# A change to a kernel

A Trainium2 kernel in raw Bass. Each change is traced through the code before it is run; then its result is given, and at the end why.

## The inputs

From the reference program:

~~~python
kernel_name = 'mk_xattn_seq_d2_seqx_r4_96d7f4'
~~~

The reference program's inputs, by name, type and shape:

~~~text
x: float32 [8, 256, 512]
ctx_2048: float32 [8, 256, 512]
L0_xattn_theta_w: float32 [128, 256]
L0_xattn_theta_b: float32 [128]
L0_xattn_phi_w: float32 [128, 256]
L0_xattn_phi_b: float32 [128]
L0_xattn_g_w: float32 [128, 256]
L0_xattn_g_b: float32 [128]
L0_xattn_w_w: float32 [256, 128]
L0_xattn_w_b: float32 [256]
L0_xattn_bn_gamma: float32 [256]
L0_xattn_bn_beta: float32 [256]
L0_xattn_bn_mean: float32 [256]
L0_xattn_bn_var: float32 [256]
L1_xattn_ln1_w: float32 [512]
L1_xattn_ln1_b: float32 [512]
L1_xattn_ln2_w: float32 [512]
L1_xattn_ln2_b: float32 [512]
L1_xattn_maa_x: float32 [512]
L1_xattn_maa_w: float32 [512]
L1_xattn_maa_k: float32 [512]
L1_xattn_maa_v: float32 [512]
L1_xattn_maa_r: float32 [512]
L1_xattn_maa_g: float32 [512]
L1_xattn_maa_w1: float32 [512, 160]
L1_xattn_maa_w2: float32 [5, 32, 512]
L1_xattn_time_decay: float32 [512]
L1_xattn_decay_w1: float32 [512, 64]
L1_xattn_decay_w2: float32 [64, 512]
L1_xattn_faaaa: float32 [32, 16, 1]
L1_xattn_Wr: float32 [512, 512]
L1_xattn_Wk: float32 [512, 512]
L1_xattn_Wv: float32 [512, 512]
L1_xattn_Wg: float32 [512, 512]
L1_xattn_Wo: float32 [512, 512]
L1_xattn_gn_w: float32 [512]
L1_xattn_gn_b: float32 [512]
L1_xattn_fmaa_k: float32 [512]
L1_xattn_fmaa_r: float32 [512]
L1_xattn_fWk: float32 [512, 512]
L1_xattn_fWr: float32 [512, 512]
L1_xattn_fWv: float32 [512, 512]
~~~

## The kernel

This version passes the check below. Parts that the changes do not touch are left out, as marked.

~~~python
from contextlib import ExitStack
import concourse.bass as bass
from concourse import mybir
from concourse.alu_op_type import AluOpType as ALU
ACT = mybir.ActivationFunctionType
F32 = mybir.dt.float32
AX = mybir.AxisListType
P = 128
EPS = 1e-5
S = 16
CHANNEL_VECTORS = ["ln1_w", "ln1_b", "ln2_w", "ln2_b", "maa_x", "maa_w", "maa_k", "maa_v", "maa_r", "maa_g",
                   "time_decay", "faaaa", "gn_w", "gn_b", "fmaa_k", "fmaa_r"]
BN_VECTORS = ["w_b", "bn_gamma", "bn_beta", "bn_mean", "bn_var"]
SQUARE = ["Wk", "Wv", "Wr", "Wg", "Wo", "fWk", "fWr", "fWv"]
def build_xattn_rwkv(nc, x_d, ctx_d, shift_d, s0_d, chan_d, bnv_d, theta_b_d, pgb_d, thetaT_d, pgT_d, ww_d,
                     maa_w1_d, maa_w2_d, dec_w1_d, low_w_d, square_d, ident_d, ones16_d, half_d, out_d):
    B, L, C = x_d.shape
    CT = C // P
    TT = L // P
    F = CT * L
    H = F // 2
    CI = P
    G = P // S
    DM, DD = 32, 64
    CHUNK = 512
    INTRA = [1, 2, 4, 8]
    LAST_OF = {1: 0, 2: 1, 4: 2, 8: 4}
    NB = P // S
    NSLOT = L // S
    MIXES = ["w", "k", "v", "r", "g"]
    SLOT_OF = {"w": 0, "k": 1, "v": 2, "r": 0, "g": 1}
    VISITS = [1, 2, 4, 8, 8]
    N_VISITS = len(VISITS)
    N_WEIGHED = [2, CT, CT, CT, CT]
    N_PRODS = [0, 2, CT, CT, CT]
    N_RED = 2 + 3 * CT
    AHEAD = [1, 2, 3]
    with ExitStack() as ctx:
        def sb(name, shape):
            return ctx.enter_context(nc.sbuf_tensor(name, shape, F32))
        def ps(name, shape):
            return ctx.enter_context(nc.psum_tensor(name, shape, F32))
        def sem(name):
            return ctx.enter_context(nc.semaphore(name))
# ... lines 45 to 50 left out
        wwT = sb("wwT", [P, L])
        maa_w1 = sb("maa_w1", [P, CT, 5 * DM])
        maa_w2 = sb("maa_w2", [P, C])
        low_w = sb("low_w", [P, C])
# ... lines 55 to 67 left out
        ctx_t = sb("ctx_t", [P, TT, C])
        zbuf = sb("zbuf", [P, F])
        theta = sb("theta", [P, C])
        att = sb("att", [P, CI])
# ... lines 72 to 79 left out
        tmix2 = sb("tmix2", [P, L])
        tmix_g = sb("tmix_g", [P, L])
        dec = sb("dec", [P, L])
        xmix = sb("xmix", [P, 3, CT, L])
        W = sb("W", [P, F])
        K = sb("K", [P, F])
        RA = sb("RA", [P, F])
# ... lines 87 to 94 left out
        RP = sb("RP", [P, CT, 2, L])
# ... lines 96 to 107 left out
        CHPA = ps("CHPA", [P, 2048])
        PB = ps("PB", [P, 1024])
        PC = ps("PC", [P, 1024])
        CH, PA = CHPA[:, 0:1024], CHPA[:, 1024:2048]
        x1_rows = nc.dram_tensor("x1_rows", [B, P, TT * C], F32, kind="Internal").ap()
        ww = tmix[:].rearrange("p (t c) -> p t c", t=TT)
        wv_mean = yred[:, 0:CT * C // S]
        D = [prod[:, 2 + ct // 2, (ct % 2) * L:(ct % 2 + 1) * L] for ct in range(CT)]
        MIX_ROWS = [[(m, maa_w2, tmix), ((m + 2) % 4, maa_w2, tmix2)] for m in range(4)]
        MIX_ROWS += [[(2, low_w, tmix_g), (3, low_w, tmix_g)]]
        MIX_COL = [[0, 1, 2, 3]] * 4 + [[0, 1, 0, 1]]
        rr = xc[:].rearrange("p c t -> p (c t)")[:, 0:F]
        krow = prod[:, 0:TT]
        U = av[:].rearrange("p two (c k) -> p (two c) k", c=CT // 2)
        squares = prod[:, 0:TT]
        s0_mean = hvar[:].rearrange("p t h -> p (t h)")[:, 0:B * CT]
        def vec(name, ct):
            i = CHANNEL_VECTORS.index(name)
            return chan[:, i, ct:ct + 1]
        def cols(t):
            return t.rearrange("p (c t) -> p c t", c=CT)
# ... lines 129 to 139 left out
        x1_mm, x1_ready, bn1_stat, bn1_aggr, rstd1_ready, z1_ready, z1_turned, xa_ready = (
            sem(n) for n in ["x1_mm", "x1_ready", "bn1_stat", "bn1_aggr", "rstd1_ready", "z1_ready", "z1_turned",
                             "xa_ready"])
        sx_ready, xxx_ready, rank_mm, tmix_ready = (sem(n) for n in ["sx_ready", "xxx_ready", "rank_mm", "tmix_ready"])
        mix_mm, mix_scaled, mix_ready = (sem(n) for n in ["mix_mm", "mix_scaled", "mix_ready"])
        dec_mm, dec2_mm, k_mm, v_mm, r_mm, g_mm = (sem(n) for n in ["dec_mm", "dec2_mm", "k_mm", "v_mm", "r_mm", "g_mm"])
# ... lines 146 to 168 left out
        def ahead(s):
            return s in AHEAD
        def layer1(s):
            if ahead(s):
                return PC, sqb, first_a[:, 0:C], first_a[:, C:C + CI], first_a[:, C + CI:C + CI + L], x_a
            return PA, zbuf, theta, att, wa, x
        def kept(s):
            if ahead(s):
                return x1_ahead, 16 * (AHEAD.index(s) + 1)
            return x1_kept, 16 * (1 + sum(1 for b in range(s) if not ahead(b)))
        def weighed(u, v):
            return sum(N_WEIGHED) * u + sum(N_WEIGHED[0:v])
        def pool_prods(u, h):
            return sum(N_PRODS) * u + sum(n for n, level in zip(N_PRODS, VISITS) if level <= h)
        def pairs(t, h, lo, n, odd):
            return t[:, lo:lo + n].rearrange("p (n two h) -> p n two h", two=2, h=h)[:, :, odd, :]
        def by_pair(ap, h):
            return ap.rearrange("p (n i j) -> p n i j", i=h, j=h)
        def part_of_visit(v, ct):
            h = VISITS[v]
            return ct * L + (v - VISITS.index(h)) * P, (P if h == 8 else L)
        def halves(t, h, odd):
            return t.rearrange("p (n two h) -> p n two h", two=2, h=h)[:, :, odd, :]
        def one_apart(t, odd):
            return t[:].rearrange("p (c n two) -> p c n two", c=CT, two=2)[:, :, :, odd]
        def sums(lo, hi):
            return CHPA[:].rearrange("p (c m) -> p c m", c=CT)[:, :, lo:hi]
        def blocks_of(t, e):
            return t.rearrange("p c (n e x) -> p c n e x", e=2, x=S)[:, :, :, e, :]
        WOFF = {2: 0, 4: F // 2, 8: F // 2 + F // 4}
        def wblocks(h):
            t = W[:] if h == 1 else wprod[:, WOFF[h]:WOFF[h] + F // h]
            return t.rearrange("p (n two) -> p n two", two=2)
        def wfactor(h, odd):
            n = F // (2 * h)
            return wblocks(h)[:, :, odd:odd + 1].to_broadcast([P, n, h])
# ... lines 205 to 207 left out
            def load_ctx(s):
                if not s:
                    return
                sp.wait_ge(pg_mm, s)
                sp.dma_start(ctx_t[:], ctx_d[s].rearrange("(t p) c -> p t c", p=P)).then_inc(ctx_in, 16)
            def load_ahead_ctx(s):
                if not ahead(s):
                    return
                if s > AHEAD[0]:
                    sp.wait_ge(pg_mm, s)
                sp.dma_start(ctx_a, ctx_d[s].rearrange("(t p) c -> p t c", p=P)).then_inc(ctx_ahead, 16)
            def load_ahead_x(s):
                if not ahead(s):
                    return
                if s > AHEAD[0]:
                    sp.wait_ge(*kept(s - 1))
                sp.dma_start(x_a[:], x_d[s].rearrange("(t p) c -> p t c", p=P)).then_inc(x_ahead, 16)
# ... lines 225 to 235 left out
            def keep_x1(s):
                sp.wait_ge(x1_ready, TT * (s + 1))
                rows = layer1(s)[5]
                sp.dma_start(x1_rows[s], rows[:].rearrange("p t c -> p (t c)")).then_inc(kept(s)[0], 16)
            def bring_x1(c):
                sp.wait_ge(*kept(c))
                if c:
                    sp.wait_ge(out_stored, 16 * c)
                else:
                    sp.wait_ge(*kept(AHEAD[-1]))
                sp.dma_start(x2[:].rearrange("p t c -> p (t c)"), x1_rows[c]).then_inc(x1_back, 16)
            def store(c):
                sp.wait_ge(out_ready, TT * (c + 1))
                sp.dma_start(out_d[c].rearrange("(t p) c -> p t c", p=P), x2[:]).then_inc(out_stored, 16)
            def load_weight(n):
                sp.dma_start(sq_w[n][:], square_d[SQUARE.index(n)].rearrange("(t p) c -> p t c", p=P)).then_inc(w_sq[n], 16)
# ... lines 252 to 273 left out
                load_ahead_x(3)
                keep_x1(3)
                load_x(2)
                load_x(3)
                load_weight("fWk")
                bring_x1(0)
                load_ctx(4)
                load_x(4)
                store(0)
                bring_x1(1)
                load_ctx(5)
                keep_x1(4)
                load_x(5)
                store(1)
                bring_x1(2)
                load_ctx(6)
                keep_x1(5)
                load_x(6)
                store(2)
                bring_x1(3)
                load_ctx(7)
                keep_x1(6)
                load_x(7)
                store(3)
                bring_x1(4)
                store(4)
                bring_x1(5)
                keep_x1(7)
                store(5)
                bring_x1(6)
                store(6)
                bring_x1(7)
                store(7)
            program()
            sp.wait_ge(out_stored, 16 * B)
        @block.tensor
        def _(pe):
            def keep_warm(bank, n):
                for _ in range(n):
                    pe.matmul(bank[:, 0:L], dec[:, 0:P], dec[:], start=True, stop=True)
            def a_phi_g(s, half, *free):
                out, c_in = layer1(s)[0], ctx_a if ahead(s) else ctx_t
                if half:
                    pass
                elif ahead(s):
                    pe.wait_ge(ctx_ahead, 16 * (AHEAD.index(s) + 1))
                    if s > AHEAD[0]:
                        pe.wait_ge(x1_ready, TT * s)
                else:
                    if s == 0:
                        pe.wait_ge(const_set, 3)
                        keep_warm(CH, 4)
                    pe.wait_ge(ctx_in, kept(s)[1])
                    if s == 0:
                        pe.wait_ge(w_pg, 16)
                for f in free:
                    pe.wait_ge(*f)
                for m in [2 * half, 2 * half + 1]:
                    for kt in range(TT):
                        mm = pe.matmul(out[:, m * 256:(m + 1) * 256], c_in[:, kt, m * P:(m + 1) * P], pgT[:, kt, :],
                                       start=(kt == 0), stop=(kt == TT - 1))
                if half:
                    mm.then_inc(pg_mm, 1)
            def a_att(s, *free):
                out, pg = layer1(s)[0:2]
                pe.wait_ge(pg_ready, s + 1)
                for f in free:
                    pe.wait_ge(*f)
                for m in range(CT):
                    mm = pe.matmul(out[:, 0:CI], pg[:, m * 256 + CI:(m + 1) * 256], pg[:, m * 256:m * 256 + CI],
                                   start=(m == 0), stop=(m == CT - 1))
                mm.then_inc(att_mm, 1)
            def a_theta(s, *free):
                out, rows = layer1(s)[0], layer1(s)[5]
                if ahead(s):
                    pe.wait_ge(x_ahead, 16 * (AHEAD.index(s) + 1))
                else:
                    pe.wait_ge(x_in, 16 * (s + 1))
                pe.wait_ge(pg_ready, s + 1)
                if s == 0:
                    pe.wait_ge(w_theta, 32)
                for f in free:
                    pe.wait_ge(*f)
                for kt in range(TT):
                    mm = pe.matmul(out[:, C:2 * C], thetaT[:, kt, :], rows[:, kt, :], start=(kt == 0), stop=(kt == TT - 1))
                mm.then_inc(theta_mm, 1)
            def a_wa(s, *free):
                out, at = layer1(s)[0], layer1(s)[3]
                pe.wait_ge(att_ready, s + 1)
                for f in free:
                    pe.wait_ge(*f)
                if s == 0:
                    pe.wait_ge(wwT_ready, 1)
                pe.matmul(out[:, CI:CI + L], at[:], wwT[:], start=True, stop=True).then_inc(wa_mm, 1)
            def a_x1(s, *free):
                out, th, w = layer1(s)[0], layer1(s)[2], layer1(s)[4]
                pe.wait_ge(theta_ready, s + 1)
                for f in free:
                    pe.wait_ge(*f)
                pe.wait_ge(wa_ready, s + 1)
                for t in range(TT):
                    pe.matmul(out[:, t * C:(t + 1) * C], w[:, t * P:(t + 1) * P], th[:],
                              start=True, stop=True).then_inc(x1_mm, 1)
            def turn_rows(rows, out, signal):
                for ct in range(CT):
                    for t in range(TT):
                        mm = pe.transpose(out[:, ct * L + t * P:ct * L + (t + 1) * P],
                                          rows[:, t * C + ct * P:t * C + (ct + 1) * P], ident[:, 0:P])
                mm.then_inc(signal, 1)
            def turn_columns(columns, out, t, signal):
                for ct in range(CT):
                    mm = pe.transpose(out[:, t * C + ct * P:t * C + (ct + 1) * P],
                                      columns[:, ct * L + t * P:ct * L + (t + 1) * P], ident[:, 0:P])
                mm.then_inc(signal, 1)
            def turn_values(values, t):
                for ct in range(CT):
                    lo = 32 * ct
                    mm = pe.matmul(CH[:, t * C + ct * P:t * C + (ct + 1) * P], values[:, ct * L + t * P:ct * L + (t + 1) * P],
                                   ident[:, lo:lo + P], start=(ct == 0), stop=False, is_transpose=True, skip_group_check=True)
                return mm
            def a_turn(s, *free):
                pe.wait_ge(z1_ready, s + 1)
                for f in free:
                    pe.wait_ge(*f)
                turn_rows(zbuf, PA, z1_turned)
            def a_ranks(a):
                if a:
                    pe.wait_ge(gate_ready, 2 * a)
                else:
                    pe.wait_ge(w_mix, 16 * 4)
                for kt in range(CT):
                    pe.wait_ge(xxx_ready, CT * a + kt + 1)
                    pe.matmul(PB[:, 512:768], maa_w1[:, kt, 0:P], zbuf[:, kt * L:(kt + 1) * L],
                              start=(kt == 0), stop=(kt == CT - 1))
                for kt in range(CT):
                    for th in range(TT):
                        mm = pe.matmul(PB[DM * th:DM * (th + 1), 768:768 + P], maa_w1[:, kt, P:P + DM],
                                       zbuf[:, kt * L + th * P:kt * L + (th + 1) * P],
                                       start=(kt == 0), stop=(kt == CT - 1))
                mm.then_inc(rank_mm, 1)
            def a_mix(a, step, *free):
                for f in free:
                    pe.wait_ge(*f)
                for ct in [0, 2, 1, 3]:
                    mm = mix_columns(PA, step, ct)
                mm.then_inc(mix_mm, 1)
            def mix_columns(out, step, ct):
                g, w2, t = MIX_ROWS[step][ct // 2]
                rows = slice(DM * g, DM * (g + 1))
                return pe.matmul(out[:, ct * L:(ct + 1) * L], w2[rows, MIX_COL[step][ct] * P:(MIX_COL[step][ct] + 1) * P],
                                 t[rows], start=True, stop=True)
            def a_first_mixes(a, *free):
                pe.wait_ge(tmix_ready, 7 * (a + 1))
                for f in free:
                    pe.wait_ge(*f)
                for lo in range(2):
                    for out, step in [(PA, 0), (PB, 1)]:
                        for ct in [lo, lo + 2]:
                            mm = mix_columns(out, step, ct)
                        if lo:
                            mm.then_inc(mix_mm, 1)
            def columns_tile(out, mt, w, rhs, signal, ready, values):
                for kt in range(CT):
                    if mt == 0:
                        pe.wait_ge(ready, values[kt])
                    mm = pe.matmul(out[:, mt * L:(mt + 1) * L], w[:, kt, mt * P:(mt + 1) * P], rhs[:, kt, :],
                                   start=(kt == 0), stop=(kt == CT - 1))
                if mt % 2:
                    mm.then_inc(signal, 1)
            def rows_part(out, t, part, w, lhs, signal):
                for kt in [2 * part, 2 * part + 1]:
                    mm = pe.matmul(out[:, t * C:(t + 1) * C], lhs[:, kt, t * P:(t + 1) * P], w[:, kt, :],
                                   start=(kt == 0), stop=(kt == CT - 1))
                if part:
                    mm.then_inc(signal, 1)
            def a_decay(a):
                pe.wait_ge(mix_scaled, 10 * a + 4)
                for kt in range(CT):
                    pe.wait_ge(mix_ready, 10 * a + 1 + kt // 2)
                    for th in range(TT):
                        mm = pe.matmul(PB[DD * th:DD * (th + 1), 0:P], dec_w1[:, kt, :], xmix[:, 0, kt, th * P:(th + 1) * P],
                                       start=(kt == 0), stop=(kt == CT - 1))
                mm.then_inc(dec_mm, 1)
            def a_decay2(a):
                pe.wait_ge(dec_ready, 4 * (a + 1))
                pe.wait_ge(tmix_ready, 7 * (a + 1))
                for ct in [0, 2, 1, 3]:
                    rows = slice(DD * (ct // 2), DD * (ct // 2 + 1))
                    mm = pe.matmul(PB[:, ct * L:(ct + 1) * L], low_w[rows, ct * P:(ct + 1) * P], dec[rows],
                                   start=True, stop=True)
                    if ct % 2:
                        mm.then_inc(dec2_mm, 1)
            def a_key(a, mt):
                if mt % 2 == 0:
                    pe.wait_ge(decay_exp, 4 * a + mt + 2)
                    if a == 0:
                        pe.wait_ge(w_sq["Wk"], 16)
                columns_tile(PB, mt, sq_w["Wk"], xmix[:, 1], k_mm, mix_ready, [10 * a + 3 + kt // 2 for kt in range(CT)])
            def a_value(a, mt):
                if mt % 2 == 0:
                    pe.wait_ge(K_ready, 2 * a + mt // 2 + 1)
                    if a == 0:
                        pe.wait_ge(wv_centred, 1)
                columns_tile(PB, mt, sq_w["Wv"], xmix[:, 2], v_mm, mix_ready, [10 * a + 5 + kt // 2 for kt in range(CT)])
            def a_receptance(a, mt):
                if mt % 2 == 0:
                    pe.wait_ge(vT_ready, 2 * a + mt // 2 + 1)
                    if a == 0:
                        pe.wait_ge(w_sq["Wr"], 16)
                columns_tile(PB, mt, sq_w["Wr"], xmix[:, 0], r_mm, mix_ready, [10 * a + 7 + kt // 2 for kt in range(CT)])
            def a_gate(a, mt):
                if mt % 2 == 0:
                    pe.wait_ge(R_ready, 2 * a + mt // 2 + 1)
                    if a == 0:
                        pe.wait_ge(w_sq["Wg"], 16)
                columns_tile(PB, mt, sq_w["Wg"], xmix[:, 1], g_mm, mix_ready, [10 * a + 9 + kt // 2 for kt in range(CT)])
            def b_visit(u, v, *free):
                if v == 0:
                    if u == 0:
                        pe.wait_ge(w_const, 32)
                    else:
                        pe.wait_ge(yn_ready, TT * u)
                    pe.wait_ge(prod_dve, 2 * (u + 1))
                else:
                    pe.wait_ge(av_ready, weighed(u, v))
                for f in free:
                    pe.wait_ge(*f)
                if v:
                    pe.wait_ge(prod_pool, sum(N_PRODS) * u + sum(N_PRODS[0:v + 1]))
                n = [L + P, L, CHUNK, CHUNK, CHUNK][v]
                for q in range(4):
                    rows = slice(32 * q, 32 * (q + 1))
                    for ct in range(CT):
                        o = 32 * ((q + ct) % 4)
                        mm = pe.matmul(CHPA[o:o + 32, ct * CHUNK:ct * CHUNK + n], ones16[rows, rows], prod[rows, ct, 0:n],
                                       start=True, stop=True)
                        if q == 3:
                            mm.then_inc(chunk_mm, 1)
            def b_turn_k(u):
                pe.wait_ge(av_ready, weighed(u + 1, 0))
                pe.wait_ge(K_up, 4 * (u + 1))
                for t in range(TT):
                    turn_columns(K, CH, t, k_turned)
            def b_turn_v(u):
                for t in range(TT):
                    pe.wait_ge(krow_ready, TT * u + t + 1)
                    turn_values(vT, t).then_inc(v_turned, 1)
            def b_sums(u, t):
                pe.wait_ge(vrow_ready, 4 * (u + 1))
                if t:
                    pe.wait_ge(U_ready, 8 * u + 4)
                for g in [0, 2, 1, 3]:
                    if g % 2:
                        pe.wait_ge(sum_begun, 4 * u + 2 * t + g // 2 + 1)
                    ne = 1 if t == 1 and g == 3 else 2
                    rows = slice(32 * g, 32 * (g + 1))
                    for ct in range(CT):
                        for q in range(4):
                            c = slice(ct * P + 32 * q, ct * P + 32 * (q + 1))
                            o = CH[32 * q:32 * (q + 1)].rearrange("p (n c k) -> p n c k", c=CT, k=32)[:, 2 * g:2 * g + ne, ct, :]
                            mm = pe.matmul(o, krow[rows, t, c], vz[rows, t, 0:ne, c], start=True, stop=True)
                    mm.then_inc(sum_mm if g % 2 else sum_begun, 1)
            def b_reads(u, t):
                if t == 0:
                    pe.wait_ge(yint_ready, len(INTRA) * (u + 1))
                    pe.wait_ge(U_ready, 8 * (u + 1))
                turn_values(yint, t)
                if t == 0:
                    pe.wait_ge(st_ready, 8 * (u + 1))
                    pe.wait_ge(st_odd, 8 * (u + 1))
                    pe.wait_ge(R_kept, 4 * (u + 1))
                for ct in range(CT):
                    for hh in range(2):
                        for q in range(4):
                            o = t * C + ct * P + hh * P // 2
                            mm = pe.matmul(CH[32 * q:32 * (q + 1), o:o + P // 2],
                                           RP[:, ct, hh, t * P + 32 * q:t * P + 32 * (q + 1)], st[:, ct, hh, 4 * t + q, :],
                                           start=False, stop=True, skip_group_check=True)
                mm.then_inc(read_mm, 1)
            def turn_rows_half(rows, t, out, signal):
                for ct in range(CT):
                    mm = pe.transpose(out[:, t * C + ct * P:t * C + (ct + 1) * P], rows[:, t * C + ct * P:t * C + (ct + 1) * P],
                                      ident[:, 0:P])
                mm.then_inc(signal, 1)
            def c_turn_y(c, t):
                pe.wait_ge(yn_ready, TT * c + t + 1)
                if c:
                    pe.wait_ge(ff_scaled, TT * (c - 1) + t + 1)
                else:
                    pe.wait_ge(x1_ready, TT * (AHEAD[-1] + 1))
                turn_rows_half(y, t, PC, y_turned)
            def c_wo(c, t, part):
                if part == 0:
                    pe.wait_ge(yg_ready, TT * c + t + 1)
                    if c == 0:
                        pe.wait_ge(wo_half, 1)
                for kt in [2 * part, 2 * part + 1]:
                    mm = pe.matmul(PC[:, t * C:(t + 1) * C], y[:, t * C + kt * P:t * C + (kt + 1) * P], sq_w["Wo"][:, kt, :],
                                   start=(kt == 0), stop=(kt == CT - 1))
                if part:
                    mm.then_inc(wo_mm, 1)
            def c_turn(c, t):
                pe.wait_ge(z2_ready, TT * c + t + 1)
                turn_rows_half(sqb, t, PC, z2_turned)
            def c_key(c, mt):
                if mt % 2 == 0:
                    if c == 0:
                        pe.wait_ge(w_sq["fWk"], 16)
                columns_tile(PC, mt, sq_w["fWk"], cols(sqb[:]), fk_mm, xk2_ready, [CT * c + kt + 1 for kt in range(CT)])
            def c_receptance(c, t, part):
                if part == 0:
                    pe.wait_ge(relu_ready, 2 * c + t + 1)
                    if c == 0:
                        pe.wait_ge(w_sq["fWr"], 16)
                pe.wait_ge(xr2_ready, CT * c + 2 * part + 2)
                rows_part(PC, t, part, sq_w["fWr"], sxc, fr_mm)
            def c_value(c, t, part):
                if part == 0:
                    pe.wait_ge(kk_ready, 2 * (c + 1))
                    pe.wait_ge(sig_ready, TT * c + t + 1)
                    if c == 0:
                        pe.wait_ge(w_sq["fWv"], 16)
                rows_part(PC, t, part, sq_w["fWv"], cols(kk[:]), fv_mm)
            def setup(s):
                if s != 0:
                    return
                pe.wait_ge(w_ident, 16)
                pe.wait_ge(ww_scaled, TT)
                for t in range(TT):
                    mm = pe.transpose(PB[:, 512 + t * P:512 + (t + 1) * P], ww[:, t, :], ident[:, 0:P])
                mm.then_inc(ww_turned, 1)
            def program():
# ... lines 606 to 991 left out
                b_visit(6, 2)
                c_value(4, 0, 1)
                a_decay2(7)
                c_value(4, 1, 0)
                a_key(7, 0)
                c_turn_y(5, 0)
                c_value(4, 1, 1)
                b_visit(6, 3)
                c_wo(5, 0, 0)
                c_wo(5, 0, 1)
                c_turn_y(5, 1)
                a_key(7, 1)
                b_visit(6, 4)
                a_key(7, 2)
                a_key(7, 3)
                b_turn_k(6)
                a_mix(7, 2, (av_ready, 126))
                b_turn_v(6)
                c_wo(5, 1, 0)
                c_wo(5, 1, 1)
                b_sums(6, 0)
                a_value(7, 0)
                a_mix(7, 3, (mix_scaled, 76))
                b_sums(6, 1)
                a_value(7, 1)
                a_value(7, 2)
                a_value(7, 3)
                c_turn(5, 0)
                a_mix(7, 4, (mix_scaled, 78))
                c_turn(5, 1)
                a_receptance(7, 0)
                a_receptance(7, 1)
                a_receptance(7, 2)
                a_receptance(7, 3)
                c_key(5, 0)
                c_key(5, 1)
                b_reads(6, 0)
                b_reads(6, 1)
                c_key(5, 2)
                c_key(5, 3)
                c_receptance(5, 0, 0)
                c_receptance(5, 0, 1)
                b_visit(7, 0, (mix_scaled, 80))
                c_receptance(5, 1, 0)
                c_receptance(5, 1, 1)
                b_visit(7, 1)
                c_value(5, 0, 0)
                c_value(5, 0, 1)
                c_value(5, 1, 0)
                c_turn_y(6, 0)
                c_value(5, 1, 1)
                c_turn_y(6, 1)
                b_visit(7, 2)
                a_gate(7, 0)
                c_wo(6, 0, 0)
                c_wo(6, 0, 1)
                b_visit(7, 3)
                c_wo(6, 1, 0)
                c_wo(6, 1, 1)
                b_visit(7, 4)
                a_gate(7, 1)
                a_gate(7, 2)
                c_turn(6, 0)
                c_turn(6, 1)
                a_gate(7, 3)
                b_turn_k(7)
                b_turn_v(7)
                c_key(6, 0)
                b_sums(7, 0)
                c_key(6, 1)
                c_key(6, 2)
                b_sums(7, 1)
                c_key(6, 3)
                c_receptance(6, 0, 0)
                c_receptance(6, 0, 1)
                c_receptance(6, 1, 0)
                c_receptance(6, 1, 1)
                c_value(6, 0, 0)
                c_value(6, 0, 1)
                b_reads(7, 0)
                b_reads(7, 1)
                c_value(6, 1, 0)
                c_value(6, 1, 1)
                c_turn_y(7, 0)
                c_turn_y(7, 1)
                c_wo(7, 0, 0)
                c_wo(7, 0, 1)
                c_wo(7, 1, 0)
                c_wo(7, 1, 1)
                c_turn(7, 0)
                c_turn(7, 1)
                c_key(7, 0)
                c_key(7, 1)
                c_key(7, 2)
                c_key(7, 3)
                c_receptance(7, 0, 0)
                c_receptance(7, 0, 1)
                c_receptance(7, 1, 0)
                c_receptance(7, 1, 1)
                c_value(7, 0, 0)
                c_value(7, 0, 1)
                c_value(7, 1, 0)
                c_value(7, 1, 1)
            program()
        @block.scalar
        def _(act):
            def a_theta(s):
                out, th = layer1(s)[0], layer1(s)[2]
                act.wait_ge(theta_mm, s + 1)
                if s == 0:
                    act.wait_ge(w_theta, 32)
                elif s != AHEAD[0]:
                    act.wait_ge(x1_mm, TT * s)
                act.activation(th[:], out[:, C:2 * C], ACT.Identity, bias=theta_b[:, 0:1]).then_inc(theta_ready, 1)
            def a_att(s):
                out, at = layer1(s)[0], layer1(s)[3]
                act.wait_ge(att_mm, s + 1)
                act.activation(at[:], out[:, 0:CI], ACT.Copy, scale=1.0 / C).then_inc(att_ready, 1)
            def a_xa(s):
                act.wait_ge(z1_turned, s + 1)
                if s:
                    act.wait_ge(mix_ready, 10 * s)
                else:
                    act.wait_ge(w_chan, 16)
                    act.wait_ge(w_shift, 16)
                act.activation(xa[:, :, 0:1], shift[:, s, 1, :].unsqueeze(2), ACT.Copy).then_inc(xa_ready, 1)
                for ct in range(CT):
                    act.activation(xa[:, ct, 1:L + 1], PA[:, ct * L:(ct + 1) * L], ACT.Identity,
                                   bias=vec("ln1_b", ct), scale=vec("ln1_w", ct)).then_inc(xa_ready, 1)
            def a_ranks(a):
                act.wait_ge(rank_mm, a + 1)
                act.activation(tmix[:], PB[:, 512:768], ACT.Tanh).then_inc(tmix_ready, 1)
                act.activation(tmix2[2 * DM:P], PB[0:2 * DM, 512:768], ACT.Tanh).then_inc(tmix_ready, 1)
                act.activation(tmix2[0:2 * DM], PB[2 * DM:P, 512:768], ACT.Tanh).then_inc(tmix_ready, 1)
                for g in [2, 3]:
                    for th in range(TT):
                        act.activation(tmix_g[DM * g:DM * (g + 1), th * P:(th + 1) * P], PB[DM * th:DM * (th + 1), 768:768 + P],
                                       ACT.Tanh).then_inc(tmix_ready, 1)
            def a_decay(a):
                act.wait_ge(dec_mm, a + 1)
                for g in range(2):
                    for th in range(TT):
                        act.activation(dec[DD * g:DD * (g + 1), th * P:(th + 1) * P], PB[DD * th:DD * (th + 1), 0:P],
                                       ACT.Tanh).then_inc(dec_ready, 1)
            def a_decay2(a):
                if a:
                    act.wait_ge(wprod_ready, 4 * (a - 1) + 1)
                    act.wait_ge(R_up, 4 * (a - 1) + 1)
                    act.wait_ge(K_up, 4 * (a - 1) + 1)
                for ct in range(CT):
                    act.wait_ge(dec2_mm, 2 * a + ct // 2 + 1)
                    act.activation(W[:, ct * L:(ct + 1) * L], PB[:, ct * L:(ct + 1) * L], ACT.Exp,
                                   bias=vec("time_decay", ct)).then_inc(decay_exp, 1)
                act.wait_ge(decay_exp, 4 * (a + 1))
                act.activation(W[:], W[:], ACT.Exp, scale=-1.0).then_inc(W_ready, 1)
            def a_key(a):
                if a:
                    act.wait_ge(k_turned, TT * a)
                for half in range(2):
                    h = slice(half * H, (half + 1) * H)
                    act.wait_ge(k_mm, 2 * a + half + 1)
                    act.activation(K[:, h], PB[:, h], ACT.Copy).then_inc(K_ready, 1)
            def a_value(a):
                if a:
                    act.wait_ge(v_turned, TT * a)
                    act.wait_ge(av_ready, weighed(a, 0))
                for half in range(2):
                    h = slice(half * H, (half + 1) * H)
                    act.wait_ge(v_mm, 2 * a + half + 1)
                    act.activation(vT[:, h], PB[:, h], ACT.Copy).then_inc(vT_ready, 1)
            def a_receptance(a):
                if a:
                    act.wait_ge(R_up, 4 * a)
                    act.wait_ge(R_kept, 4 * a)
                    act.wait_ge(prod_pool, pool_prods(a - 1, 8))
                for half in range(2):
                    h = slice(half * H, (half + 1) * H)
                    act.wait_ge(r_mm, 2 * a + half + 1)
                    act.activation(RA[:, h], PB[:, h], ACT.Copy).then_inc(R_ready, 1)
            def a_gate(a):
                if a > 1:
                    act.wait_ge(yg_ready, TT * (a - 1))
                for half in range(2):
                    h = slice(half * H, (half + 1) * H)
                    act.wait_ge(g_mm, 2 * a + half + 1)
                    act.activation(gate[:, a % 2, h], PB[:, h], ACT.Tanh, scale=0.5).then_inc(gtanh_ready, 1)
            def b_keep_r(u):
                act.wait_ge(R_up, 4 * (u + 1))
                act.wait_ge(edge_set, 3)
                if u:
                    act.wait_ge(read_mm, TT * u)
                for e in range(2):
                    for hh in range(2):
                        src, dst = slice(64 * hh, 64 * (hh + 1)), slice(64 * e, 64 * (e + 1))
                        act.activation(blocks_of(RP[dst, :, hh, :], e), blocks_of(cols(RA[src]), e), ACT.Copy).then_inc(R_kept, 1)
            def b_block_decay(u):
                act.wait_ge(wprod_ready, 4 * (u + 1))
                act.wait_ge(chunk_mm, N_VISITS * CT * (u + 1))
                act.wait_ge(edge_set, 3)
                for ct in range(CT):
                    act.activation(D[ct].rearrange("p (t n) -> p t n", t=S),
                                   wblock[:, ct, 0:NSLOT].unsqueeze(1).to_broadcast([P, S, NSLOT]),
                                   ACT.Copy).then_inc(D_ready, 1)
            def b_krow(u):
                act.wait_ge(chunk_mm, N_VISITS * CT * (u + 1))
                for t in range(TT):
                    act.wait_ge(k_turned, TT * u + t + 1)
                    act.activation(krow[:, t, :], CH[:, t * C:(t + 1) * C], ACT.Copy).then_inc(krow_ready, 1)
            def b_vrow(u):
                act.wait_ge(w_const, 32)
                if u:
                    act.wait_ge(sum_mm, 4 * u)
                for t in range(TT):
                    act.wait_ge(v_turned, TT * u + t + 1)
                    for e in range(2):
                        act.activation(vz[:, t, e, :], CH[:, t * C:(t + 1) * C], ACT.Copy,
                                       scale=half[:, e:e + 1]).then_inc(vrow_ready, 1)
            def b_first(u):
                act.wait_ge(red_ready, N_RED * (u + 1))
                act.wait_ge(s0_centred, 1)
                act.activation(U.rearrange("p c (t n) -> p c t n", n=NSLOT)[:, :, :, 0:1],
                               s0[:, u * CT:(u + 1) * CT, :].unsqueeze(3), ACT.Copy).then_inc(U_first, 1)
            def b_sums(u, t):
                act.wait_ge(red_ready, N_RED * (u + 1))
                act.wait_ge(w_const, 32)
                n = NB if t == 0 else NB - 1
                for ct in range(CT):
                    act.wait_ge(sum_mm, 4 * u + 2 * t + 2)
                    src = CH[:].rearrange("p (n c e k) -> p c e k n", c=CT, e=2, k=S)[:, ct, :, :, 0:n]
                    act.activation(U[:, ct, :].rearrange("p (k n) -> p k n", n=NSLOT)[:, :, NB * t + 1:NB * t + 1 + n],
                                   src[:, 0], ACT.Copy, scale=half[:, 0:1]).then_inc(U_half, 1)
            def b_expand(u, q, e):
                act.wait_ge(scanned, CT * (u + 1))
                act.wait_ge(edge_set, 3)
                if u:
                    act.wait_ge(read_mm, TT * u)
                src, dst, lo = slice(32 * q, 32 * (q + 1)), 64 * e + 32 * (q % 2), 32 * (q % 2)
                blocks = U[src].rearrange("p c (k n e) -> p c n e k", n=NSLOT // 2, e=2)[:, :, :, e, :]
                act.activation(st[dst:dst + 32, :, q // 2, :, lo:lo + S], blocks, ACT.Copy,
                               scale=half[src, 0:1]).then_inc(st_ready, 1)
            def b_square(u, t):
                act.wait_ge(read_mm, TT * u + t + 1)
                act.wait_ge(sum_mm, 4 * (u + 1))
                act.activation(squares[:, t, :], CH[:, t * C:(t + 1) * C], ACT.Square, scale=0.25).then_inc(hsq_ready, 1)
            def b_std(u, t):
                act.wait_ge(hvar_ready, TT * u + t + 1)
                act.activation(hvar[:, t, :], hvar[:, t, :], ACT.Sqrt, bias=eps_c[:, 0:1]).then_inc(hstd_ready, 1)
            def c_affine(c, t):
                act.wait_ge(y_turned, TT * c + t + 1)
                for ct in range(CT):
                    h = slice(t * C + ct * P, t * C + (ct + 1) * P)
                    act.activation(y[:, h], PC[:, h], ACT.Identity, bias=vec("gn_b", ct),
                                   scale=vec("gn_w", ct)).then_inc(ya_ready, 1)
            def c_xc(c, t):
                act.wait_ge(z2_turned, TT * c + t + 1)
                if c:
                    act.wait_ge(ff_scaled, TT * c)
                if t == 0:
                    act.activation(xc[:, :, 0:1], shift[:, c, 0, :].unsqueeze(2), ACT.Copy).then_inc(xc_ready, 1)
                for ct in range(CT):
                    act.activation(xc[:, ct, 1 + t * P:1 + (t + 1) * P], PC[:, t * C + ct * P:t * C + (ct + 1) * P], ACT.Identity,
                                   bias=vec("ln2_b", ct), scale=vec("ln2_w", ct)).then_inc(xc_ready, 1)
            def c_relu(c):
                if c:
                    act.wait_ge(fv_mm, TT * c)
                for half in range(2):
                    h = slice(half * H, (half + 1) * H)
                    act.wait_ge(fk_mm, 2 * c + half + 1)
                    act.activation(kk[:, h], PC[:, h], ACT.Relu).then_inc(relu_ready, 1)
                for half in range(2):
                    h = slice(half * H, (half + 1) * H)
                    act.wait_ge(relu_ready, 2 * c + half + 1)
                    act.activation(kk[:, h], kk[:, h], ACT.Square).then_inc(kk_ready, 1)
            def c_sig(c):
                act.wait_ge(xr2_ready, CT * (c + 1))
                for t in range(TT):
                    h = slice(t * C, (t + 1) * C)
                    act.wait_ge(fr_mm, TT * c + t + 1)
                    act.activation(rr[:, h], PC[:, h], ACT.Tanh, scale=0.5).then_inc(sig_ready, 1)
            def setup(s):
                if s != 0:
                    return
                act.wait_ge(w_sq["Wo"], 16)
                act.activation(sq_w["Wo"][:], sq_w["Wo"][:], ACT.Copy, scale=0.5).then_inc(wo_half, 1)
# ... lines 1276 to 1280 left out
            act.dma_start(shift[:], shift_d).then_inc(w_shift, 16)
            act.dma_start(maa_w1[:], maa_w1_d.rearrange("(t p) c -> p t c", p=P)).then_inc(w_mix, 16)
            act.dma_start(maa_w2[:], maa_w2_d).then_inc(w_mix, 16)
            act.dma_start(low_w[:], low_w_d).then_inc(w_mix, 16)
# ... lines 1285 to 1288 left out
            act.wait_ge(const_set, 2)
            act.activation(act_warm[:], eps_c[:, 0:1], ACT.Tanh)
            def program():
                a_theta(0)
# ... lines 1293 to 1574 left out
        def _(dve):
            def a_phi_g(s):
                out, pg = layer1(s)[0:2]
                dve.wait_ge(pg_mm, s + 1)
                if s == 0:
                    dve.wait_ge(w_bias, 16)
                elif not ahead(s):
                    dve.wait_ge(rank_mm, s)
                dve.tensor_tensor(pg[:].rearrange("p (m c) -> p m c", m=CT), out[:].rearrange("p (m c) -> p m c", m=CT),
                                  pg_bias[:].unsqueeze(1).to_broadcast([P, CT, 2 * CI]), ALU.add).then_inc(pg_ready, 1)
            def a_wa(s):
                out, w = layer1(s)[0], layer1(s)[4]
                dve.wait_ge(wa_mm, s + 1)
                dve.tensor_copy(w[:], out[:, CI:CI + L]).then_inc(wa_ready, 1)
            def a_x1(s):
                out, rows = layer1(s)[0], layer1(s)[5]
                for t in range(TT):
                    if s == 0:
                        dve.wait_ge(ww_scaled, TT + 3)
                    dve.wait_ge(x1_mm, TT * s + t + 1)
                    dve.scalar_tensor_tensor(rows[:, t, :], out[:, t * C:(t + 1) * C], bn_t[:, t:t + 1], rows[:, t, :],
                                             ALU.add, ALU.add).then_inc(x1_ready, 1)
# ... lines 1597 to 1606 left out
            def a_z(s):
                dve.wait_ge(rstd1_ready, s + 1)
                if ahead(s):
                    dve.wait_ge(rank_mm, s)
                for t in range(TT):
                    i = dve.tensor_scalar(zbuf[:, t * C:(t + 1) * C], x[:, t, :], mv[:, t, 0:1], rstd[:, t:t + 1],
                                          ALU.subtract, ALU.mult)
                i.then_inc(z1_ready, 1)
            def a_shift(s):
                if s == 0:
                    dve.wait_ge(w_chan, 16)
                for ct in range(CT):
                    dve.wait_ge(xa_ready, 5 * s + ct + 2)
                    dve.tensor_tensor(sx[:, ct, :], xa[:, ct, 0:L], xa[:, ct, 1:L + 1], ALU.subtract).then_inc(sx_ready, 1)
                    if ct:
                        a_shifted(s, ct - 1)
                a_shifted(s, CT - 1)
            def a_shifted(s, ct):
                dve.wait_ge(sx_ready, CT * s + ct + 1)
                dve.scalar_tensor_tensor(zbuf[:, ct * L:(ct + 1) * L], sx[:, ct, :], vec("maa_x", ct), xa[:, ct, 1:L + 1],
                                         ALU.mult, ALU.add).then_inc(xxx_ready, 1)
            def a_mix(a, step):
                name = MIXES[step]
                dve.wait_ge(mix_mm, 5 * a + step + 1)
                if name == "w" and a:
                    dve.wait_ge(r_mm, 2 * a)
                if name == "k" and a:
                    dve.wait_ge(g_mm, 2 * a)
                if name == "v" and a:
                    dve.wait_ge(v_mm, 2 * a)
                if name == "r":
                    dve.wait_ge(dec_mm, a + 1)
                if name == "g":
                    dve.wait_ge(k_mm, 2 * (a + 1))
                src = PB if name == "k" else PA
                for ct in range(CT):
                    i = dve.scalar_tensor_tensor(xmix[:, SLOT_OF[name], ct, :], src[:, ct * L:(ct + 1) * L],
                                                 vec("maa_" + name, ct), sx[:, ct, :], ALU.add, ALU.mult)
                    if ct % 2:
                        i.then_inc(mix_scaled, 1)
            def a_gate(a):
                for half in range(2):
                    h = slice(half * H, (half + 1) * H)
                    dve.wait_ge(gtanh_ready, 2 * a + half + 1)
                    dve.scalar_tensor_tensor(gate[:, a % 2, h], gate[:, a % 2, h], 1.0, PB[:, h],
                                             ALU.add, ALU.mult).then_inc(gate_ready, 1)
            def b_prod(u):
                if u:
                    dve.wait_ge(hvar_ready, TT * u)
                dve.wait_ge(K_ready, 2 * (u + 1))
                dve.wait_ge(R_ready, 2 * (u + 1))
                for ct in range(CT):
                    i = dve.scalar_tensor_tensor(prod[:, ct, 0:L], RA[:, ct * L:(ct + 1) * L], vec("faaaa", ct),
                                                 K[:, ct * L:(ct + 1) * L], ALU.mult, ALU.mult)
                i.then_inc(prod_dve, 1)
            def b_prod1(u):
                if u:
                    dve.wait_ge(hvar_ready, TT * u)
                dve.wait_ge(K_ready, 2 * (u + 1))
                dve.wait_ge(R_ready, 2 * (u + 1))
                dve.tensor_tensor(prod[:, :, L:L + P], one_apart(RA, 1), one_apart(K, 0), ALU.mult).then_inc(prod_dve, 1)
# ... lines 1668 to 1735 left out
            def b_add(u, h):
                if h == 1:
                    dve.wait_ge(av_ready, weighed(u, 1))
                else:
                    dve.wait_ge(red_ready, N_RED * u + 2 + CT * (LAST_OF[h] - 1))
                    dve.wait_ge(yint_ready, len(INTRA) * u + INTRA.index(h))
                o = halves(yint[:], h, 1)
                dve.tensor_tensor(o, o, yred[:].rearrange("p (n h) -> p n h", h=h), ALU.add).then_inc(yint_ready, 1)
            def b_sums(u, t):
                n = NB if t == 0 else NB - 1
                for ct in range(CT):
                    dve.wait_ge(U_half, 8 * u + 4 * t + 4)
                    src = CH[:].rearrange("p (n c e k) -> p c e k n", c=CT, e=2, k=S)[:, ct, :, :, 0:n]
                    o = U[:, ct, :].rearrange("p (k n) -> p k n", n=NSLOT)[:, :, NB * t + 1:NB * t + 1 + n]
                    dve.scalar_tensor_tensor(o, src[:, 1], half[:, 1:2], o, ALU.mult, ALU.add).then_inc(U_ready, 1)
            def b_scan(u):
                dve.wait_ge(U_first, u + 1)
                dve.wait_ge(U_ready, 8 * (u + 1))
                for ct in range(CT):
                    dve.wait_ge(D_ready, CT * u + ct + 1)
                    dve.tensor_tensor_scan(U[:, ct, :], D[ct], U[:, ct, :], 0.0, ALU.mult, ALU.add).then_inc(scanned, 1)
# ... lines 1757 to 1768 left out
            def b_norm(u, t):
                dve.wait_ge(hsq_ready, TT * u + t + 1)
                dve.tensor_reduce(hvar[:, t, :], squares[:, t, :].rearrange("p (h s) -> p h s", s=S), AX.X,
                                  ALU.add).then_inc(hvar_ready, 1)
# ... lines 1773 to 1783 left out
            def c_gate(c, t):
                dve.wait_ge(ya_ready, 8 * c + 4 * (t + 1))
                dve.wait_ge(gate_ready, 2 * (c + 1))
                o = y[:, t * C:(t + 1) * C].rearrange("p (c t) -> p c t", c=CT)
                dve.tensor_tensor(o, o, cols(gate[:, c % 2])[:, :, t * P:(t + 1) * P], ALU.mult).then_inc(yg_ready, 1)
            def c_x2(c, t):
                dve.wait_ge(x1_back, 16 * (c + 1))
                dve.wait_ge(wo_mm, TT * c + t + 1)
                dve.tensor_tensor(x2[:, t, :], PC[:, t * C:(t + 1) * C], x2[:, t, :], ALU.add).then_inc(x2_ready, 1)
                dve.wait_ge(x2_ready, TT * c + t + 1)
                dve.bn_stats(stats2[:, t, :], x2[:, t, :]).then_inc(bn2_stat, 1)
                dve.wait_ge(bn2_stat, TT * c + t + 1)
                dve.bn_aggr(mv2[:, t, :], stats2[:, t, :]).then_inc(bn2_aggr, 1)
            def c_z(c, t):
                dve.wait_ge(rstd2_ready, TT * c + t + 1)
                if c:
                    dve.wait_ge(fk_mm, 2 * c)
                else:
                    dve.wait_ge(att_mm, AHEAD[-1] + 1)
                dve.tensor_scalar(sqb[:, t * C:(t + 1) * C], x2[:, t, :], mv2[:, t, 0:1], rstd2[:, t:t + 1],
                                  ALU.subtract, ALU.mult).then_inc(z2_ready, 1)
# ... lines 1805 to 1816 left out
            def c_shift_r(c):
                dve.wait_ge(sxc_ready, c + 1)
                for ct in range(CT):
                    dve.scalar_tensor_tensor(sxc[:, ct, :], sxc[:, ct, :], vec("fmaa_r", ct), xc[:, ct, 1:L + 1],
                                             ALU.mult, ALU.add).then_inc(xr2_ready, 1)
            def c_out(c, t):
                h = slice(t * C, (t + 1) * C)
                dve.wait_ge(fv_mm, TT * c + t + 1)
                dve.wait_ge(sig_ready, TT * c + t + 1)
                dve.scalar_tensor_tensor(rr[:, h], rr[:, h], 1.0, PC[:, h], ALU.add, ALU.mult).then_inc(ff_scaled, 1)
                dve.wait_ge(ff_scaled, TT * c + t + 1)
                dve.scalar_tensor_tensor(x2[:, t, :], rr[:, h], 0.5, x2[:, t, :], ALU.mult,
                                         ALU.add).then_inc(out_ready, 1)
            def scale_output_weights(s):
                if s != 0:
                    return
                W_B, BETA, MEAN = 0, 2, 3
# ... lines 1834 to 1841 left out
            def turn_output_weights(s):
                if s != 0:
                    return
                dve.wait_ge(ww_turned, 1)
                dve.tensor_copy(wwT[:], PB[:, 512:512 + L]).then_inc(wwT_ready, 1)
            def centre_values(s):
                if s != 0:
# ... lines 1849 to 2342 left out
        def _(pool):
            def a_rstd(s):
                pool.wait_ge(bn1_aggr, TT * (s + 1))
                pool.tensor_tensor(mv[:, :, 1], mv[:, :, 1], eps_c[:], ALU.add).then_inc(var1_eps, 1)
                pool.wait_ge(var1_eps, s + 1)
                pool.tensor_tensor(rstd[:], mv[:, :, 1], neg_half[:], ALU.pow).then_inc(rstd1_ready, 1)
            def c_rstd(c, t):
                pool.wait_ge(bn2_aggr, TT * c + t + 1)
                pool.tensor_tensor(mv2[:, t, 1:2], mv2[:, t, 1:2], eps_c[:, t:t + 1], ALU.add).then_inc(var2_eps, 1)
                pool.wait_ge(var2_eps, TT * c + t + 1)
                pool.tensor_tensor(rstd2[:, t:t + 1], mv2[:, t, 1:2], neg_half[:, t:t + 1], ALU.pow).then_inc(rstd2_ready, 1)
            def a_mix(a, step):
                for ct in [0, 2]:
                    pool.wait_ge(mix_scaled, 10 * a + 2 * step + ct // 2 + 1)
                    m = xmix[:, SLOT_OF[MIXES[step]], ct:ct + 2]
                    pool.tensor_tensor(m, m, xa[:, ct:ct + 2, 1:L + 1], ALU.add).then_inc(mix_ready, 1)
# ... lines 2359 to 2389 left out
            GAMMA, VAR = 1, 4
# ... lines 2391 to 2530 left out
def kernel(**inputs):
# ... lines 2532 to 2534 left out
    B, L, C = inputs["x"].shape
# ... lines 2536 to 2546 left out
    arrays = {
# ... lines 2548 to 2557 left out
        "ww": a0["w_w"],
        "maa_w1": a1["maa_w1"],
        "maa_w2": np.concatenate([w2[0:P, 0:C // 2], np.roll(w2[0:P, C // 2:], P // 2, axis=0)], axis=1),
        "dec_w1": a1["decay_w1"],
# ... lines 2562 to 2569 left out
    for name, a in arrays.items():
        a = np.ascontiguousarray(a)
        feed["in_" + name] = a
        args.append(nc.dram_tensor("in_" + name, a.shape, mybir.dt.from_np(a.dtype), kind="ExternalInput").ap())
    args.append(nc.dram_tensor("out_x", (B, L, C), F32, kind="ExternalOutput").ap())
# ... lines 2575 to 2578 left out
~~~

## The check

Each version is built for the chip and then run in the instruction-level simulator with its race detector on. The run must end, and the outputs must be finite and agree with the reference within bounds. A version can fail by a data race, a semaphore race, a deadlock, NaN or inf, wrong values, a read of memory that it has not written, or a refusal by the build. The simulator fills memory that was never written with NaN and refuses most reads of bytes that still belong to an earlier tile. The race detector takes semaphore waits and drains, with what follows from them, as order. Queue order serves between TensorE's matmuls and transposes, except in the row-tile case below; on another engine it does not order a compute instruction's write after an earlier compute instruction's read, whatever the distance. It also counts as data races, when nothing orders them, two engines on one PSUM bank and 32-partition quadrant, reads included; two matmuls from different row tiles of one tiling mode into one bank and quadrant; and two Pool instructions in which different Q7 cores both read or both write the same 16 partitions, the cores being counted from each operand's start partition. A wait on an engine's compute instruction covers its earlier compute instructions. Most reads of SBUF or PSUM bytes last written under another tensor's name are refused, padding included.

## Change 1, to the kernel above

~~~diff
--- before.py
+++ after.py
@@ -406,9 +406,9 @@
                     pe.matmul(PB[:, 512:768], maa_w1[:, kt, 0:P], zbuf[:, kt * L:(kt + 1) * L],
                               start=(kt == 0), stop=(kt == CT - 1))
                 for kt in range(CT):
-                    for th in range(TT):
-                        mm = pe.matmul(PB[DM * th:DM * (th + 1), 768:768 + P], maa_w1[:, kt, P:P + DM],
-                                       zbuf[:, kt * L + th * P:kt * L + (th + 1) * P],
+                    for n in range(4):
+                        mm = pe.matmul(PB[DM * n:DM * (n + 1), 768:768 + L // 4], maa_w1[:, kt, P:P + DM],
+                                       zbuf[:, kt * L + n * L // 4:kt * L + (n + 1) * L // 4],
                                        start=(kt == 0), stop=(kt == CT - 1))
                 mm.then_inc(rank_mm, 1)
             def a_mix(a, step, *free):
@@ -423,7 +423,7 @@
                 return pe.matmul(out[:, ct * L:(ct + 1) * L], w2[rows, MIX_COL[step][ct] * P:(MIX_COL[step][ct] + 1) * P],
                                  t[rows], start=True, stop=True)
             def a_first_mixes(a, *free):
-                pe.wait_ge(tmix_ready, 7 * (a + 1))
+                pe.wait_ge(tmix_ready, 11 * (a + 1))
                 for f in free:
                     pe.wait_ge(*f)
                 for lo in range(2):
@@ -456,7 +456,7 @@
                 mm.then_inc(dec_mm, 1)
             def a_decay2(a):
                 pe.wait_ge(dec_ready, 4 * (a + 1))
-                pe.wait_ge(tmix_ready, 7 * (a + 1))
+                pe.wait_ge(tmix_ready, 11 * (a + 1))
                 for ct in [0, 2, 1, 3]:
                     rows = slice(DD * (ct // 2), DD * (ct // 2 + 1))
                     mm = pe.matmul(PB[:, ct * L:(ct + 1) * L], low_w[rows, ct * P:(ct + 1) * P], dec[rows],
@@ -1124,9 +1124,9 @@
                 act.activation(tmix2[2 * DM:P], PB[0:2 * DM, 512:768], ACT.Tanh).then_inc(tmix_ready, 1)
                 act.activation(tmix2[0:2 * DM], PB[2 * DM:P, 512:768], ACT.Tanh).then_inc(tmix_ready, 1)
                 for g in [2, 3]:
-                    for th in range(TT):
-                        act.activation(tmix_g[DM * g:DM * (g + 1), th * P:(th + 1) * P], PB[DM * th:DM * (th + 1), 768:768 + P],
-                                       ACT.Tanh).then_inc(tmix_ready, 1)
+                    for n in range(4):
+                        act.activation(tmix_g[DM * g:DM * (g + 1), n * L // 4:(n + 1) * L // 4],
+                                       PB[DM * n:DM * (n + 1), 768:768 + L // 4], ACT.Tanh).then_inc(tmix_ready, 1)
             def a_decay(a):
                 act.wait_ge(dec_mm, a + 1)
                 for g in range(2):
~~~

### Trace

1. Hunks in order.
 - PE `a_ranks`: the second group goes from `th in range(TT)` to `n in range(4)`. Output is `PB[DM * n:DM * (n + 1), 768:768 + L // 4]`; the moving operand is a quarter of each `zbuf` block.
 - PE `a_first_mixes`: the wait on `tmix_ready` goes from 7 to 11 per item.
 - PE `a_decay2`: the same change of constant.
 - ACT `a_ranks`: the loop for `tmix_g` goes from two column parts to four, reading PB at 32n and writing columns n·L/4 onwards.

2. Sizes. `PB` has 1024 fp32 columns and is addressed up to `(mt + 1) * L` with mt = 3, so L = 256 and TT = 2. `prod[rows, ct, 0:n]` and `CHPA` of 2048 as CT chunks of 512 give CT = 4 and C = 512. DM = 32. `PB` spans two banks, columns 0..511 and 512..1023; the changed columns 768..831 lie in the second.

3. Do the new slices cover the same time columns? `kt * L + n * L // 4` parses as kt·256 + (n·256)//4.
 - kt = 0, n = 0: `zbuf[:, 0:64]`, output `PB[0:32, 768:832]`.
 - kt = 2, n = 1: `zbuf[:, 576:640]`, output `PB[32:64, 768:832]`.
 - kt = 3, n = 3: `zbuf[:, 960:1024]`, output `PB[96:128, 768:832]`.
 Each output is 64 wide, matching its moving operand. The stationary `maa_w1[:, kt, P:P + DM]` is columns 128..159 of 5·DM = 160, giving 32 output partitions. The four parts tile 256 columns exactly once.

4. Is an output starting at partition 96 legal for K = 128, M = 32? The Trainium skill's tensor engine page allows column tiles starting at 0, 32, 64 and 96, with the output's start partition choosing the tile. Here n = 3 gives 96 and ends at 128. The row side starts at partition 0 and spans all 128 rows, so the row tile is 0 for every n. The operand shapes are legal.

5. Does a `start` in the new group damage the first group? The first loop writes `PB[:, 512:768]` over all four quadrants and ends with `stop=(kt == CT - 1)` before the second loop begins. Per the PSUM page of the Trainium skill, the clear touches written-bits only, over the whole bank in the written quadrants. It leaves the finished sums in 512..767 intact, and nothing adds to them again before ACT reads them.

6. Do the four interleaved groups clear each other? Order is kt = 0 with n = 0, 1, 2, 3, then kt = 1 and so on. Each n owns one quadrant: 0..31, 32..63, 64..95, 96..127. The clear at n = 1 covers quadrant 1 only, so quadrant 0's bits for 768..831 stay set. At kt = 1, n = 0 has `start` false and adds to the kt = 0 sum. The last is kt = 3, n = 3. Each quadrant receives one start and three additions, so the sums are right.

7. Can two matmuls from different row tiles meet in one bank and quadrant? Both groups use all 128 contraction rows, so no second row tile exists in this function. `a_gate` before it also uses full rows. Earlier small-row matmuls into PB's second bank come from `a_decay2` and `mix_columns`. For a > 0, `a_ranks` starts with `pe.wait_ge(gate_ready, 2 * a)`, which follows their results through the gate chain. The enlarged group adds no quadrant that `PB[:, 512:768]` had not already written.

8. Is PB free in partitions 64..127, columns 768..831, newly written here? The last readers in the previous item are ACT's gate tanh and DVE's `gate` product on `PB[:, h]`. `gate_ready` reaches 2a only after DVE has read both halves, and each DVE read waited for `gtanh_ready`. For a = 0 the only earlier printed content of this bank is the transpose at 512..767, copied by DVE in `turn_output_weights`. The first group already writes this bank on all partitions, so whatever orders that orders the new quadrants: PE carries no semaphore change between them. The caller order in `program` is partly left out.

9. Does `rank_mm` cover all producers? `mm` after the loops is kt = 3, n = 3, the last issued. Matmuls complete in program order, so the increment comes after all of them. ACT's `act.wait_ge(rank_mm, a + 1)` therefore precedes every read, and no PE write is left in the bank to collide with ACT.

10. Does ACT put the quarters in the right places? For g = 2, n = 0: `PB[0:32, 768:832]` to `tmix_g[64:96, 0:64]`. For g = 2, n = 3: `PB[96:128, 768:832]` to `tmix_g[64:96, 192:256]`. For g = 3, n = 2: `PB[64:96, 768:832]` to `tmix_g[96:128, 128:192]`. Input and output are each 32 by 64, starting on a quadrant boundary. Both row groups get all 256 columns, which is what `t[rows]` reads through `(2, low_w, tmix_g), (3, low_w, tmix_g)`. No unwritten column of `tmix_g` is read, and ACT never reads PB columns 832..895.

11. Semaphore arithmetic. One call to ACT `a_ranks` increments once for `tmix`, twice for `tmix2`, and 2·4 = 8 times for `tmix_g`: 11. Item 0 waits for 11, item 3 for 44, item 7 for 88. All increments come from ACT in its own order. A wait at 11(a + 1) is met only by the last activation of item a. A count of 7 would have passed after g = 2's four parts; the two printed waits both moved. Other uses could stand only in left-out lines such as `program`, and none is assumed.

12. Is there a write-after-read danger on `PB` after the ACT reads? `a_first_mixes` writes PB through `(PB, 1)`, ct 2 and 3 in the second bank. Its `pe.wait_ge(tmix_ready, 11 * (a + 1))` follows the g = 3, n = 3 read. `a_decay2` writes `PB[:, 512:1024]` after the same count. Both are closed by those waits.

13. Could ACT overwrite `tmix_g` while PE still reads the previous item's? The reader is `a_mix(a - 1, 4)`, issued on PE before the next `a_ranks`: `gate_ready` at 2a depends on `g_mm`, hence on the mixed gate input from step 4. ACT waits on `rank_mm` for item a, a later PE instruction, so those reads are finished. The extra ACT instructions wait on nothing new, so no cycle is added.

14. `zbuf` reuse: the second loop reads all four kt blocks after the first loop waited `xxx_ready` up to 4a + 4. The later DVE writer `a_z` waits `rank_mm` when ahead, and the signal is still on the last reader. The other writer is `a_phi_g` for layer 1's non-ahead items, with its own `rank_mm` wait. Both hold.

15. Weighing: no fault found. The riskiest new access is the matmul and ACT read of `PB[96:128, 768:832]`. It is closed by `mm.then_inc(rank_mm, 1)` on the final matmul before the reads, and by the waits for 11·(a + 1) before reuse. The remaining doubt is a use of `tmix_ready` in unprinted lines. The forecast is that the version passes.

Verdict before the run: it passes the check (chance of passing: 95 in 100).

### Result

The version passed the check. It also gave the right result on a Trainium2 chip.

## Why change 1 passed

A near version failed with a data race:

~~~text
PsumBankConflict: PSUM bank conflict (core 0): PE WRITE(PB) and the earlier Activation READ(PB) both use PSUM bank 5, partitions 0-31, and nothing orders them: the earlier instruction is Activation instruction #67 and engine PE is only synchronized with Activation instructions through #62.
Prior Instruction I-5044 : ACT Activation out=[dt.float32@tmix_g_set+24576:[[256, 32], [1, 64]]] in=[dt.float32@PB_set+768:[[1024, 32], [1, 64]], 0, 1, 0] func=ActivationFunctionType.Tanh  update:S[tmix_ready]++1
[cut]
~~~

From that version to this one:

~~~diff
--- before.py
+++ after.py
@@ -424,5 +424,5 @@
                                  t[rows], start=True, stop=True)
             def a_first_mixes(a, *free):
-                pe.wait_ge(tmix_ready, 11 * a + 3)
+                pe.wait_ge(tmix_ready, 11 * (a + 1))
                 for f in free:
                     pe.wait_ge(*f)
~~~

The tightest place is `PB`'s second bank, which ACT reads in eight `tmix_g` parts while PE waits to refill it. `a_first_mixes` writes `PB` columns 512 to 1023 through `(PB, 1)`, ct 2 and 3. Its moving operands are only `tmix` and `tmix2`, complete at 11a + 3. The rest of the count protects the bank, with the sums that ACT still has to read from it, not these operands.

Each ACT `a_ranks` call gives 1 + 2 + 8 = 11 increments. `pe.wait_ge(tmix_ready, 11 * (a + 1))` is met only by the g = 3, n = 3 read.

The near version waited for `11 * a + 3`. Its message names a read of `PB` at column 768, partitions 0-31, into `tmix_g` at 24576 / 256 = partition 96: g = 3, n = 0, the eighth activation. PE was synchronized only through #62, five before #67, so the third: exactly the count of 3. The PE instruction is not named; likely the ct = 2 matmul of step 1, the first into that bank.

The deciding rule is in the PSUM skill page and the message: two engines on one bank and quadrant need an order, whatever the columns. The new matmuls themselves keep one quadrant per n, each with one start and three additions, and `rank_mm` rises on the last.

The trace in hindsight. The forecast was right. Steps 11 and 12 decided it: 11 increments per item, and PE's refill of `PB` behind the g = 3, n = 3 read. The near run bears out step 12's danger.

Step 14 is false in "The other writer is": besides `a_z` and `a_phi_g`, `a_shifted` writes `zbuf`. It is held through `sx_ready`, `xa_ready`, `z1_turned` and `z1_ready`, so it follows that item's `a_z`, and the finding stands. Step 10's "ACT never reads PB columns 832..895" holds only inside ACT `a_ranks`: `a_key`, `a_value`, `a_receptance`, `a_gate` and `a_decay2` on ACT read those columns after PE has written them again, so nothing follows from it.

Steps 8 and 11 left the call order and other uses of `tmix_ready` to the unprinted `program`. The pass settles both for the simulator. The right result on the chip was reported separately.

To carry over. When an activation loop that drains a PSUM bank is split into more parts, recount its increments and check that the next TensorE write to that bank waits for the last read, even if its own operands are ready sooner.
